# A change to a kernel

A Trainium2 kernel in raw Bass. Each change is traced through the code before it is run; then its result is given, and at the end why.

## The inputs

From the reference program:

~~~python
kernel_name = 'mk_flamingo_gated_d1_seqx_r8_a998d9'
~~~

The reference program's inputs, by name, type and shape:

~~~text
x: float32 [4, 256, 256]
ctx_1024: float32 [4, 256, 128]
g_xattn: float32 [1]
g_ffn: float32 [1]
L0_xattn_in_proj_w: float32 [256, 128]
L0_xattn_conv_w: float32 [256, 4]
L0_xattn_conv_b: float32 [256]
L0_xattn_x_proj_w: float32 [40, 256]
L0_xattn_dt_proj_w: float32 [256, 8]
L0_xattn_dt_proj_b: float32 [256]
L0_xattn_A_log: float32 [256, 16]
L0_xattn_D: float32 [256]
L0_ffn_gate_w: float32 [256, 8]
L0_ffn_w0: float32 [8, 256, 512]
L0_ffn_w1: float32 [8, 256, 512]
L0_ffn_wo: float32 [8, 512, 256]
L0_ffn_decoder_segment_ids: int32 [4, 256]
L0_ffn_decoder_positions: int32 [4, 256]
~~~

## The kernel

This version passes the check below. Parts that the changes do not touch are left out, as marked.

~~~python
from contextlib import ExitStack
import numpy as np
import concourse.bass as bass
from concourse import mybir
F32 = mybir.dt.float32
F32R = mybir.dt.float32r
I32 = mybir.dt.int32
U32 = mybir.dt.uint32
ALU = mybir.AluOpType
ACT = mybir.ActivationFunctionType
AX_X = mybir.AxisListType.X
P = 128
B, L, DX = 4, 256, 256
DM, DI, DS, DC, DR = 128, 256, 16, 4, 8
E, MH, TOPK = 8, 512, 2
TOK = B * L
NBLK = TOK // P
NQ = 2
QB = B // NQ
QT = QB * L
QBLK = QT // P
NT = NQ * DS * 2
SLOTS = (TOK * TOPK - E) // P + E
EPS = 1e-5
GATE_AT = (34, 35)
TURN_X_AT, X_OUT_AT, BASE_AT, BASE_OUT_AT = (10, 23), (16, 29), (17, 30), (23, 35)
TURN_GZ_AT, ROUTER_AT, RANKS_AT = 34, 40, 46
RESIDUAL_AT = (37, 38)
VARIANCE_AT = 39
RSTD_AT = 41
BEST_AT = 43
PLACE_AT = 49
ROOT_AT = 41
NORM_AT = (43, 45)
UNROLL = 6
WARM = (2, 3, 1)
SPLITS = tuple((w, e, k) for w, experts in ((1, range(6)), (0, range(E)), (1, range(6, E))) for e in experts for k in range(2))
SPLIT_AT = (4, 7, 10, 13, 16, 20, 24, 28, 32) + tuple(range(34, 64, 2))
POOL_SPLITS = 28
COLS = SLOTS + SLOTS % 2
BC_HI, BC_LO = 32, 64
RING = 4
C_RING = 4
def build(nc, x, ctx_1024, g_xattn, g_ffn, in_proj_w, conv_w, conv_b, x_proj_w, dt_proj_w, dt_proj_b,
          A_log, D, gate_w, w0, w1, wo, out):
    stack = ExitStack()
    with stack:
        def sb(name, shape, dt=F32):
            return stack.enter_context(nc.sbuf_tensor(name, shape, dt))
        def sem(name):
            return stack.enter_context(nc.semaphore(name))
# ... lines 52 to 54 left out
        WO = sb("WO", [P, E, 4, DX])
# ... lines 56 to 58 left out
        def early_part(n):
            taken[0] += n
            return early[:, taken[0] - n:taken[0]]
        ctx_sb = early_part(NBLK * DM).rearrange("p (t d) -> p t d", t=NBLK)
        ctxT = early_part(B * (L + DC - 1)).rearrange("p (b l) -> p b l", b=B)
        tapw = early_part(2 * DC * DM).rearrange("p (h k d) -> p h k d", h=2, k=DC)
# ... lines 65 to 74 left out
        BC = sb("BC", [P, NQ, QT], F32R)
# ... lines 76 to 78 left out
        delta_sb, du_sb = (in_WO(n).rearrange("p e k n -> p (e k n)").rearrange("p (q h t) -> p q h t", q=NQ, h=2) for n in (0, 1))
        zs = in_WO(2).rearrange("p e k n -> p (e k n)").rearrange("p (t d) -> p t d", t=NBLK)
        C_rep = in_WO(3).rearrange("p e k n -> p (e k n)").rearrange("p (r t) -> p r t", r=C_RING)
        sel = sb("sel", [P, 2 * DS], F32R)
        at_dA = nc.sbuf_base
        dA = sb("dA", [P, 2, QT])
# ... lines 85 to 89 left out
        u = sb("u", [P, NQ, 2, QT])
        xn = u[:, :, :, :].rearrange("p q h t -> p (q h t)").rearrange("p (t d) -> p t d", t=NBLK)
        xs = sb("xs", [P, NBLK, DX])
        ident = sb("ident", [P, P])
        ones = sb("ones", [P, P])
        before = sb("before", [P, P])
        Aneg = sb("Aneg", [P, 2, DS])
        xprojT = sb("xprojT", [P, 2, BC_LO + 2 * DS])
        dtw_sb = sb("dtw_sb", [P, 2, DR])
        dtwT = sb("dtwT", [DR, 2, P])
        convw = sb("convw", [P, 2, DC])
        cols = sb("cols", [P, 3, 2])
        scratch = sb("scratch", [1, 1])
        vec_rows = sb("vec_rows", [6, P])
        gates = sb("gates", [P, 2])
        tg = sb("tg", [P, 2])
        stats = sb("stats", [P, 2, NBLK, 6])
        mv = sb("mv", [P, 2, NBLK, 2])
        vare = sb("vare", [P, 2, NBLK])
        std = sb("std", [P, 2, NBLK])
        rstd = sb("rstd", [P, 2, NBLK])
        nmr = sb("nmr", [P, NBLK])
        gate_sb = sb("gate_sb", [P, 2, E])
        lg = sb("lg", [P, QT])
        xproj_sb = lg[0:DR + 2 * DS, 0:DX]
        ended = lg[:, 0:SLOTS * E].rearrange("p (s e) -> p s e", e=E)
        gc, gc_gz = sb("gc", [P, 2, E]), sb("gc_gz", [P, 2, E])
        base = sb("base", [P, NBLK, E])
        logits = sb("logits", [P, NBLK, E])
        top = sb("top", [P, NBLK, 8])
        topi = sb("topi", [P, NBLK, 8], U32)
        topf = sb("topf", [P, NBLK, TOPK])
        iota_e = sb("iota_e", [P, QBLK, E])
        result_id = sb("result_id", [P, NQ, TOPK, QBLK])
# ... lines 124 to 131 left out
        count = sb("count", [P, NQ, E])
        iota_k = sb("iota_k", [P, E, NBLK])
        over = sb("over", [P, E, NBLK])
        tiles = sb("tiles", [P, E])
        tile_end = sb("tile_end", [P, E])
# ... lines 137 to 151 left out
        x_at = sb("x_at", [P, COLS], U32)
        gap = sb("gap", [P, NBLK])
        egap = sb("egap", [P, NBLK])
        eden = sb("eden", [P, NBLK])
        wts = sb("wts", [P, NQ, TOPK, QBLK])
        w_at = sb("w_at", [P, COLS])
        sp_exp = [dA[:, h, :] for h in range(2)] + [tapwT[:, h, :, :].rearrange("p k e -> p (k e)") for h in range(2)]
        delta, du = ([t[:, q, h, :] for q in range(NQ) for h in range(2)] for t in (delta_sb, du_sb))
        hid = dA
        def overlay(name, shape, offset):
            return nc.alloc_sbuf_tensor_at(name, shape, F32R, offset=offset)
        x_tile = [hC[:, 0, i * DX:(i + 1) * DX] for i in range(2)]
        row_hot = overlay("row_hot", [P, NQ * TOPK * QBLK, P], at_states)
        slot_w = overlay("slot_w", [P, 2, NQ * TOPK * QBLK, COLS], at_dA)
        w_hi, w_lo = (overlay(name, [P, NQ * TOPK * QBLK], at_dA + (6 + i) * 512) for i, name in enumerate(("w_hi", "w_lo")))
        slot_id = overlay("slot_id", [P, NQ * TOPK * QBLK, COLS], at_hC + 2 * DX * 4)
        xT_hi_t = overlay("xT_hi", [P, 2, 2, P], at_states + QT * 4)
        xT_lo_t = overlay("xT_lo", [P, 2, 2, P], at_states)
        hidT_hi, hidT_lo = (overlay(n, [P, 4, P], at_states + b * QT * 4) for n, b in (("hidT_hi", 2), ("hidT_lo", 3)))
        WO_hi, WO_lo = (overlay(n, [P, 4, DX], at_u + b * 4 * DX * 4) for n, b in (("WO_hi", 0), ("WO_lo", 1)))
        xT_hi, xT_lo = ([t[:, i, :, :] for i in range(2)] for t in (xT_hi_t, xT_lo_t))
        W0_hi, W1_hi = overlay("W0_hi", [P, E, 2, MH], at_W0_hi), overlay("W1_hi", [P, E, 2, MH], at_W1_hi)
        W0_lo, W1_lo = overlay("W0_lo", [P, E, 2, MH], at_W), overlay("W1_lo", [P, E, 2, MH], at_W + E * 2 * MH * 4)
        y_tile = [lg[:, i * DX:(i + 1) * DX] for i in range(2)]
        dt_lo = xT[0:DR, :, :]
        PD = [stack.enter_context(nc.psum_tensor(f"PD{i}", [P, 512], F32)) for i in range(2)]
        PU = [stack.enter_context(nc.psum_tensor(f"PU{i}", [P, 512], F32)) for i in range(2)]
        PY = stack.enter_context(nc.psum_tensor("PY", [P, 2, QT], F32))
        PZ = [stack.enter_context(nc.psum_tensor(f"PZ{i}", [P, 512], F32)) for i in range(2)]
        bank = [PD[0][:, :], PD[1][:, :], PU[0][:, :], PU[1][:, :], PY[:, 0, :], PY[:, 1, :], PZ[0][:, :], PZ[1][:, :]]
        xprojT_ps = [bank[3][:, h * 64:h * 64 + DR + 2 * DS] for h in range(2)]
        dtwT_ps = [bank[3][0:DR, (h + 1) * P:(h + 2) * P] for h in range(2)]
        cols_ps = bank[3][:, 3 * P:3 * P + 6]
        gate_sum = bank[3][:, 3 * P + 8:3 * P + 8 + E]
        inwT_ps = bank[0][:, 0:2 * P]
        CONV = [bank[i] for i in (0, 1)]
        XI = [bank[i] for i in (2, 4)]
        XD = [bank[i][0:BC_LO + 2 * DS, :] for i in (5, 4)]
        DRAW = [bank[i] for i in (6, 7, 6, 7)]
        DEC, BCR = bank[0:2], bank[2:4]
        LOGITS, RANKS = ((bank[7], bank[7]), (bank[0], bank[1])), (bank[6], bank[2])
        TABLE, WARMED = bank[3], bank[4]
        x_rows = nc.dram_tensor("x_rows", [TOK, DX], F32, kind="Internal").ap()
        ld = {n: sem("ld_" + n) for n in ("ctx", "inw", "convw", "small", "x", "gates", "w", "wo")}
        consts = sem("consts")
        tapw_ok, ctxT_ps, ctxT_ok, tapT_ps, tapT_ok = map(sem, ("tapw_ok", "ctxT_ps", "ctxT_ok", "tapT_ps", "tapT_ok"))
        smallT_ps, small_ok, Aexp_ok, Aneg_ok, sel_ok = map(sem, ("smallT_ps", "small_ok", "Aexp_ok", "Aneg_ok", "sel_ok"))
        tanh_ok, stats_ok, std_ok, rstd_ok, zs_ok = map(sem, ("tanh_ok", "stats_ok", "std_ok", "rstd_ok", "zs_ok"))
        inwT_ps_ok, inwT_ok, xi_ps = map(sem, ("inwT_ps_ok", "inwT_ok", "xi_ps"))
        taps_ok = [sem("taps_ok0"), sem("taps_ok1")]
        conv_ps, u_ok, xd_ps, dt_ok, bc_hi, bc_lo, draw_ps, abs_ok, relu_ok, sp_exp_ok, sp_ln_ok, one_plus, rest_ok, base_ok = map(
            sem, ("conv_ps", "u_ok", "xd_ps", "dt_ok", "bc_hi", "bc_lo", "draw_ps", "abs_ok", "relu_ok", "sp_exp_ok", "sp_ln_ok",
                  "one_plus", "rest_ok", "base_ok"))
        delta_ok, du_ok = sem("delta_ok"), sem("du_ok")
        dec_clear, b_ps, c_ps, c_ok = sem("dec_clear"), sem("b_ps"), sem("c_ps"), sem("c_ok")
        skip_ok, gz_ok, turned_ps = sem("skip_ok"), sem("gz_ok"), sem("turned_ps")
        exp_done, dbu_done, scan_done, hc_done, y_done = map(sem, ("exp_done", "dbu_done", "scan_done", "hc_done", "y_done"))
        row_f_ok = sem("row_f_ok")
        x_stored, row_hot_ok, slot_id_ok, table_ps, y_at_ok, x_at_ok = map(
            sem, ("x_stored", "row_hot_ok", "slot_id_ok", "table_ps", "y_at_ok", "x_at_ok"))
        x2_ok, stats2_ok, std2_ok, rstd2_ok, xn_ok, logit_ps = map(
            sem, ("x2_ok", "stats2_ok", "std2_ok", "rstd2_ok", "xn_ok", "logit_ps"))
        gc_ok, xT_turned, xT_kept, base_ps, base_kept = map(
            sem, ("gc_ok", "xT_turned", "xT_kept", "base_ps", "base_kept"))
        route, mask_ok, rank_ps, rank_out, egap_ok, slots_ok = map(
            sem, ("route", "mask_ok", "rank_ps", "rank_out", "egap_ok", "slots_ok"))
        W_hi_ok, W_lo_pool, W_lo_dve, xT_split = map(sem, ("W_hi_ok", "W_lo_pool", "W_lo_dve", "xT_split"))
        w_hi_ok, w_lo_ok = sem("w_hi_ok"), sem("w_lo_ok")
        gap_ok, cols_ok, table_set = sem("gap_ok"), sem("cols_ok"), sem("table_set")
        x_in = [sem("x_in0"), sem("x_in1")]
        xT_ps, xT_ok, g_ps, u_ps, silu_ok, hid_ok, hidT_ps, hidT_ok, hidT_split, WO_ok, WO_split, y_ps, y_sb = map(
            sem, ("xT_ps", "xT_ok", "g_ps", "u_ps", "silu_ok", "hid_ok", "hidT_ps", "hidT_ok", "hidT_split", "WO_ok", "WO_split",
                  "y_ps", "y_sb"))
        y_out = [sem("y_out0"), sem("y_out1")]
        slot_hot_ok, wts_ok, slot_w_ok, w_at_ps, w_at_ok = map(sem, ("slot_hot_ok", "wts_ok", "slot_w_ok", "w_at_ps", "w_at_ok"))
        stored = sem("stored")
        block = stack.enter_context(nc.Block())
        def whole_part(i):
            w, e, k = SPLITS[i]
            return (W0, W1)[w][:, e, k, :]
        def hi_part(i):
            w, e, k = SPLITS[i]
            return (W0_hi, W1_hi)[w][:, e, k, :]
        def lo_part(i):
            w, e, k = SPLITS[i]
            return (W0_lo, W1_lo)[w][:, e, k, :]
        def rows_hot(eng, q):
            n = TOPK * QBLK
            rf = row_f[:, q, :, :].rearrange("p k t -> p (k t)").rearrange("p (n o) -> p n o", o=1).to_broadcast((P, n, P))
            ri = iota_row[:, :].rearrange("p (o r) -> p o r", o=1).to_broadcast((P, n, P))
            eng.wait_ge(row_f_ok, q + 1)
            eng.tensor_tensor(row_hot[:, q * n:(q + 1) * n, :], ri, rf, ALU.is_equal).then_inc(row_hot_ok, 1)
        def delta_and_du(eng, c):
            eng.wait_ge(sp_ln_ok, c + 1)
            eng.wait_ge(base_ok, c + 1)
            eng.tensor_tensor(delta[c], sp_ln[c], sp_rest[c], ALU.add).then_inc(delta_ok, 1)
            eng.wait_ge(delta_ok, c + 1)
            eng.tensor_tensor(du[c], delta[c], u[:, c // 2, c % 2, :], ALU.mult).then_inc(du_ok, 1)
        @block.sync
        def _(sp):
# ... lines 252 to 260 left out
            def store_rows(q):
                sp.wait_ge(xn_ok, QBLK * (q + 1))
                sp.dma_start(x_rows[q * QT:(q + 1) * QT, :].rearrange("(t p) d -> p t d", p=P),
                             xn[:, q * QBLK:(q + 1) * QBLK, :]).then_inc(x_stored, 16)
                sp.wait_ge(x2_ok, (q + 1) * QB)
                sp.dma_start(out[q * QT:(q + 1) * QT, :].rearrange("(t p) d -> p t d", p=P),
                             xs[:, q * QBLK:(q + 1) * QBLK, :]).then_inc(stored, 16)
            def load_WO(n):
                for e in range(2 * n, 2 * n + 2):
                    sp.dma_start(WO[:, e, :, :], wo[e].rearrange("(k p) n -> p k n", p=P)).then_inc(ld["wo"], 16)
# ... lines 271 to 283 left out
        def _(pool):
# ... lines 285 to 289 left out
            pool.wait_ge(consts, 2)
            pool.tensor_tensor(sel[:, :], ident[:, BC_HI:BC_HI + 2 * DS], ident[:, BC_LO:BC_LO + 2 * DS], ALU.add).then_inc(sel_ok, 1)
            pool.memset(ones[:, :], 1.0).then_inc(consts, 1)
            pool.memset(before[:, :], 1.0).then_inc(consts, 1)
# ... lines 294 to 297 left out
            pool.memset(carry[:, :, 0:1], 0.0).then_inc(consts, 1)
            for tab, pattern in ((iota_e, [[0, QBLK], [1, E]]), (iota_c, [[0, 1], [1, COLS]]), (iota_k, [[0, E], [P, NBLK]]),
                                 (iota_s, [[1, SLOTS], [0, E]])):
                pool.iota(tab[:, :, :], pattern=pattern, base=0, channel_multiplier=0,
# ... lines 302 to 308 left out
            def softplus_base(c):
                pool.wait_ge(relu_ok, c + 1)
                pool.wait_ge(rest_ok, c + 1)
                pool.tensor_tensor(sp_rest[c], sp_relu[c], sp_rest[c], ALU.subtract).then_inc(base_ok, 1)
            def lower(i):
                pool.wait_ge(W_hi_ok, i + 1)
                pool.tensor_tensor(lo_part(i), whole_part(i), hi_part(i), ALU.subtract).then_inc(W_lo_pool, 1)
            def times_C(at, end):
                for n in range(at, end):
                    pair = n // 2
                    pool.wait_ge(c_ok, pair + 1)
                    pool.wait_ge(scan_done, n + 1)
                    if n >= 2:
                        pool.wait_ge(y_done, n - 1)
                    pool.tensor_tensor(hC[:, n % 2, :], states[:, n % RING, :], C_rep[:, pair % C_RING, :], ALU.mult).then_inc(hc_done, 1)
                    if n in SPLIT_AT:
                        lower(SPLIT_AT.index(n))
# ... lines 326 to 336 left out
            def x_gather(s):
                if s >= 2:
                    pool.wait_ge(xT_ps, s - 1)
                pool.indirect_dma_start(out=x_tile[s % 2], out_offset=None, in_=x_rows,
                                        in_offset=bass.IndirectOffsetOnAxis(ap=x_at[:, s:s + 1], axis=0)).then_inc(x_in[s % 2], 16)
            for s in range(4):
                x_gather(s)
            pool.wait_ge(stored, 16 * NQ)
            for s in range(SLOTS):
                if s + 4 < SLOTS:
                    x_gather(s + 4)
                if s:
                    pool.wait_ge(y_out[1 - s % 2], 16 * ((s + 1) // 2))
                pool.wait_ge(y_sb, s + 1)
                pool.indirect_dma_start(out=out, out_offset=bass.IndirectOffsetOnAxis(ap=y_at[:, s:s + 1], axis=0),
                                        in_=y_tile[s % 2], in_offset=None, compute_op=ALU.add).then_inc(y_out[s % 2], 16)
        @block.scalar
        def _(act):
            for v, vec in enumerate((conv_b, dt_proj_b, D)):
                act.dma_start(vec_rows[2 * v:2 * v + 2, :], vec.rearrange("(h p) -> h p", p=P)).then_inc(ld["small"], 16)
            act.dma_start(xproj_sb[:, :], x_proj_w).then_inc(ld["small"], 16)
            act.dma_start(dtw_sb[:, :, :], dt_proj_w.rearrange("(h p) r -> p h r", p=P)).then_inc(ld["small"], 16)
            act.dma_start(Aneg[:, :, :], A_log.rearrange("(h p) n -> p h n", p=P)).then_inc(ld["small"], 16)
            act.dma_start(gate_sb[:, :, :], gate_w.rearrange("(k p) e -> p k e", p=P)).then_inc(ld["small"], 16)
            for i, gv in enumerate((g_xattn, g_ffn)):
                act.dma_start(gates[:, i:i + 1], gv.rearrange("(a n) -> a n", a=1).to_broadcast((P, 1))).then_inc(ld["gates"], 16)
            act.wait_ge(inwT_ps_ok, 1)
            act.activation(inwT, inwT_ps, ACT.Copy).then_inc(inwT_ok, 1)
            for h in range(2):
                act.wait_ge(tapT_ps, h + 1)
                act.activation(tapwT[:, h, :, :].rearrange("p k e -> p (k e)"), bank[6 + h], ACT.Copy).then_inc(tapT_ok, 1)
            act.wait_ge(ld["gates"], 32)
            act.activation(tg[:, :], gates[:, :], ACT.Tanh).then_inc(tanh_ok, 1)
            act.wait_ge(stats_ok, NBLK * 2 + 1)
            act.activation(std[:, 0, :], vare[:, 0, :], ACT.Sqrt).then_inc(std_ok, 1)
            act.wait_ge(cols_ok, 1)
            def normed(blocks):
                act.wait_ge(rstd2_ok, 2 * (blocks[-1] // QBLK + 1))
                for i in blocks:
                    act.activation(xn[:, i, :], xs[:, i, :], ACT.Identity, bias=nmr[:, i:i + 1],
                                   scale=rstd[:, 1, i:i + 1]).then_inc(xn_ok, 1)
            def x_out(q):
                for k in range(2):
                    act.wait_ge(xT_turned, 2 * q + k + 1)
                    if q:
                        act.wait_ge(base_ps, q)
                    act.activation(xT[:, k, :], PZ[k][:, :], ACT.Copy).then_inc(xT_kept, 1)
            def base_out(q):
                act.wait_ge(base_ps, q + 1)
                act.activation(base[:, q * QBLK:(q + 1) * QBLK, :].rearrange("p t e -> p (t e)"), PZ[0][:, 0:QBLK * E], ACT.Copy).then_inc(base_kept, 1)
            def upper(i):
                act.activation(hi_part(i), whole_part(i), ACT.Copy).then_inc(W_hi_ok, 1)
            def silu_u(c):
                q, h = divmod(c, 2)
                if q:
                    act.wait_ge(taps_ok[h], DC)
                else:
                    act.wait_ge(conv_ps, c + 1)
                act.activation(u[:, q, h, :], u[:, q, h, :] if q else CONV[c], ACT.Silu, bias=cols[:, 0, h:h + 1]).then_inc(u_ok, 1)
            def silu_z(i):
                act.activation(zs[:, i, :], xs[:, i, :], ACT.Silu, bias=nmr[:, i:i + 1],
                               scale=rstd[:, 0, i:i + 1]).then_inc(zs_ok, 1)
            act.wait_ge(rstd_ok, 2)
            for i in range(2):
                silu_z(i)
            silu_u(0)
            for i in range(2, 7):
                silu_z(i)
            for c in range(1, 2 * NQ):
                silu_u(c)
            silu_z(7)
            act.preload_act_table_set("natural_log_exp_and_others")
            act.wait_ge(ld["small"], 16 * 7)
            act.activation(Aneg[:, :, :], Aneg[:, :, :], ACT.Exp).then_inc(Aexp_ok, 1)
            def magnitude(c):
                act.wait_ge(relu_ok, c + 1)
                act.activation(sp_exp[c], DRAW[c], ACT.Abs, bias=cols[:, 1, c % 2:c % 2 + 1]).then_inc(abs_ok, 1)
            def exponent(c):
                act.wait_ge(abs_ok, c + 1)
                act.activation(sp_exp[c], sp_exp[c], ACT.Exp, scale=-1.0).then_inc(sp_exp_ok, 1)
            def logarithm(c):
                act.wait_ge(sp_exp_ok, c + 1)
                act.activation(sp_ln[c], sp_exp[c], ACT.Ln, bias=1.0).then_inc(sp_ln_ok, 1)
            def rows_hi(q):
                act.wait_ge(dt_ok, q + 1)
                act.wait_ge(consts, 3)
                act.activation(BC[0:BC_LO + 2 * DS, q, :], XD[q], ACT.Copy).then_inc(bc_hi, 1)
            def decay(at, end):
                for n in range(at, end):
                    q, pair, h = n // (2 * DS), n // 2, n % 2
                    if n in X_OUT_AT:
                        x_out(X_OUT_AT.index(n))
                    if n in BASE_OUT_AT:
                        base_out(BASE_OUT_AT.index(n))
                    if n in SPLIT_AT:
                        if n == SPLIT_AT[0]:
                            act.wait_ge(ld["w"], 16 * 2 * E)
                        if SPLITS[SPLIT_AT.index(n)] == (0, 0, 0):
                            act.wait_ge(delta_ok, 2 * NQ)
                            act.wait_ge(sp_ln_ok, 2 * NQ)
                        upper(SPLIT_AT.index(n))
                    if h == 0:
                        act.wait_ge(c_ps, pair + 1)
                        if pair >= C_RING:
                            act.wait_ge(hc_done, 2 * (pair - C_RING + 1))
                        act.activation(C_rep[:, pair % C_RING, :], BCR[(pair + 1) % 2], ACT.Copy).then_inc(c_ok, 1)
                    act.wait_ge(delta_ok, 2 * q + h + 1)
                    if n >= 2:
                        act.wait_ge(scan_done, n - 1)
                    act.activation(DEC[n % 2].rearrange("p (b l) -> p b l", b=QB)[:, :, 1:L],
                                   delta[2 * q + h].rearrange("p (b l) -> p b l", b=QB)[:, :, 1:L],
                                   ACT.Exp, scale=Aneg[:, h, pair % DS:pair % DS + 1]).then_inc(exp_done, 1)
            def root(q):
                act.wait_ge(stats2_ok, (q + 1) * (2 * QBLK + 1))
                act.activation(std[:, 1, q * QBLK:(q + 1) * QBLK], vare[:, 1, q * QBLK:(q + 1) * QBLK], ACT.Sqrt).then_inc(std2_ok, 1)
            rows_hi(0)
            rows_hi(1)
            magnitude(0)
            magnitude(1)
            exponent(0)
            exponent(1)
            logarithm(0)
            logarithm(1)
            act.wait_ge(Aneg_ok, 1)
            act.wait_ge(dec_clear, 2)
            decay(0, 4)
            magnitude(2)
            decay(4, 5)
            magnitude(3)
            decay(5, 6)
            exponent(2)
            decay(6, 7)
            exponent(3)
            decay(7, 8)
            logarithm(2)
            decay(8, 9)
            logarithm(3)
            decay(9, ROOT_AT)
            root(0)
            act.preload_act_table_set("natural_log_exp_and_others")
            decay(ROOT_AT, NORM_AT[0])
            normed((0, 1))
            decay(NORM_AT[0], NORM_AT[1])
            normed((2, 3))
            decay(NORM_AT[1], NT)
            act.wait_ge(exp_done, NT)
            act.activation(scratch[:, :], std[0:1, 0, 0:1], ACT.Sqrt).then_inc(table_set, 1)
            act.wait_ge(b_ps, NT // 2)
            act.wait_ge(c_ps, NT // 2)
            for i in range(len(SPLIT_AT), len(SPLITS)):
                upper(i)
            root(1)
            normed(range(QBLK, NBLK))
            act.wait_ge(gap_ok, 1)
            act.activation(egap[:, :], gap[:, :], ACT.Exp).then_inc(egap_ok, 1)
            act.wait_ge(table_set, 1)
            act.activation(scratch[:, :], std[0:1, 0, 0:1], ACT.Silu).then_inc(table_set, 1)
            act.wait_ge(ld["wo"], 16 * E)
            act.wait_ge(x_stored, 16 * NQ)
            def xT_out(s, i):
                act.wait_ge(xT_ps, s + 1)
                if not (isinstance(s, int) and s < 2):
                    act.wait_ge(u_ps, s - 1)
                act.activation(xT_hi[i].rearrange("p k t -> p (k t)"), bank[6][:, i * DX:(i + 1) * DX], ACT.Copy).then_inc(xT_ok, 1)
            def silu(s, i):
                act.wait_ge(g_ps, s + 1)
                if not (isinstance(s, int) and s < 2):
                    act.wait_ge(hidT_ps, s - 1)
                act.activation(hid[:, i, :], bank[i][:, :], ACT.Silu).then_inc(silu_ok, 1)
            def hidT_out(s, i):
                act.wait_ge(hidT_ps, s + 1)
                if not (isinstance(s, int) and s < 1):
                    act.wait_ge(y_ps, s)
                act.activation(hidT_hi[:, :, :].rearrange("p k t -> p (k t)"), bank[4 + i], ACT.Copy).then_inc(hidT_ok, 1)
            def WO_out(s):
                expert = act.value_load(slot_tab[0:1, bass.ds(s, 1)], min_val=0, max_val=E - 1)
                if not (isinstance(s, int) and s < 1):
                    act.wait_ge(y_ps, s)
                for h in range(2):
                    cut = slice(2 * h, 2 * h + 2)
                    act.activation(WO_hi[:, cut, :].rearrange("p k n -> p (k n)"),
                                   WO[:, bass.ds(expert, 1), cut, :].rearrange("p o k n -> p (o k n)"), ACT.Copy).then_inc(WO_ok, 1)
            def y_out_of_bank(s, i, reused):
                act.wait_ge(y_ps, s + 1)
                if reused is not None:
                    act.wait_ge(y_out[i], reused)
                act.activation(y_tile[i], bank[7][:, i * DX:(i + 1) * DX], ACT.Copy,
                               scale=w_at[:, bass.ds(s, 1)]).then_inc(y_sb, 1)
            def expert_tile(s, i, reused):
                hidT_out(s, i)
                if not (isinstance(s, int) and s + 2 >= SLOTS):
                    xT_out(s + 2, i)
                if not (isinstance(s, int) and s < 1):
                    y_out_of_bank(s - 1, 1 - i, reused)
                if not (isinstance(s, int) and s + 1 >= SLOTS):
                    silu(s + 1, 1 - i)
                    WO_out(s + 1)
# ... lines 534 to 548 left out
        def _(pe):
            pe.wait_ge(consts, 3)
            pe.wait_ge(ld["ctx"], 16)
            for t in range(NBLK):
                pe.transpose(bank[4 + t // 4][:, (t % 4) * P:(t % 4 + 1) * P], ctx_sb[:, t, :], ident[:, :]).then_inc(ctxT_ps, 1)
            pe.wait_ge(ld["inw"], 16)
# ... lines 555 to 564 left out
            for h in range(2):
                pe.matmul(XI[h].rearrange("p (b l) -> p b l", b=QB), inwT[:, h * P:(h + 1) * P], ctxT[:, QB:, DC - 1:],
                          start=True, stop=True).then_inc(xi_ps, 1)
            pe.wait_ge(ld["small"], 16 * 7)
            for h in range(2):
                pe.transpose(xprojT_ps[h], xproj_sb[:, h * P:(h + 1) * P], ident[0:DR + 2 * DS, 0:DR + 2 * DS])
                pe.transpose(dtwT_ps[h], dtw_sb[:, h, :], ident[:, :])
            pe.wait_ge(consts, 4)
            for k in range(2):
                pe.matmul(gate_sum, ones[:, :], gate_sb[:, k, :], start=(k == 0), stop=(k == 1))
            pe.transpose(cols_ps, vec_rows[:, :], ident[0:6, 0:6]).then_inc(smallT_ps, 1)
            for h in range(2):
                pe.wait_ge(tapT_ok, h + 1)
                for k in range(DC):
                    mm = pe.matmul(CONV[h].rearrange("p (b l) -> p b l", b=QB), tapwT[:, h, k, :],
                                   ctxT[:, 0:QB, k:k + L], start=(k == 0), stop=(k == DC - 1))
                mm.then_inc(conv_ps, 1)
            def x_dbl(q):
                for h in range(2):
                    mm = pe.matmul(XD[q], xprojT[:, h, :], u[:, q, h, :], start=(h == 0), stop=(h == 1))
                mm.then_inc(xd_ps, 1)
            def delta_raw(q):
                pe.wait_ge(dt_ok, q + 1)
                for h in range(2):
                    if q:
                        pe.wait_ge(abs_ok, h + 1)
                    pe.matmul(DRAW[2 * q + h], dtwT[:, h, :], dt_lo[:, q, :], start=True, stop=True).then_inc(draw_ps, 1)
            pe.wait_ge(small_ok, 4)
            pe.wait_ge(u_ok, 2)
            x_dbl(0)
            pe.wait_ge(u_ok, 4)
            x_dbl(1)
            delta_raw(0)
            def spread_B(pair):
                pe.wait_ge(bc_lo, pair // DS + 1)
                if pair:
                    pe.wait_ge(c_ok, pair)
                pe.matmul(BCR[pair % 2], sel[:, pair % DS:pair % DS + 1].to_broadcast((P, P)), BC[:, pair // DS, :], start=True, stop=True).then_inc(b_ps, 1)
            def spread_C(pair):
                pe.wait_ge(bc_lo, pair // DS + 1)
                if pair:
                    pe.wait_ge(dbu_done, 2 * pair)
                pe.matmul(BCR[(pair + 1) % 2], sel[:, DS + pair % DS:DS + pair % DS + 1].to_broadcast((P, P)), BC[:, pair // DS, :], start=True, stop=True).then_inc(c_ps, 1)
            def sum_states(n):
                q, m, h = n // (2 * DS), n // 2 % DS, n % 2
                pe.wait_ge(hc_done, n + 1)
                if q and m == 0:
                    pe.wait_ge(gz_ok, h + 1)
                pe.matmul(PY[:, h, :], ident[:, :], hC[:, n % 2, :], start=(m == 0), stop=(m == DS - 1)).then_inc(y_done, 1)
            def through(at, end):
                for n in range(at, end):
                    ahead = n // 2 + 2
                    if ahead < NT // 2 and n % 2 == 0:
                        spread_C(ahead)
                    sum_states(n)
                    if ahead + 1 < NT // 2 and n % 2 == 0:
                        spread_B(ahead + 1)
            def turn_x(q):
                if q:
                    pe.wait_ge(base_kept, q)
                else:
                    pe.wait_ge(abs_ok, 2 * NQ)
                for k in range(2):
                    for r in range(QBLK):
                        mm = pe.transpose(PZ[k][:, r * P:(r + 1) * P], xs[:, q * QBLK + r, k * P:(k + 1) * P], ident[:, :])
                    mm.then_inc(xT_turned, 1)
            def base_logits(q):
                pe.wait_ge(xT_kept, 2 * q + 2)
                pe.wait_ge(gc_ok, 1)
                for r in range(QBLK):
                    for k in range(2):
                        mm = pe.matmul(PZ[0][:, r * E:(r + 1) * E], xT[:, k, r * P:(r + 1) * P], gc[:, k, :], start=(k == 0), stop=(k == 1))
                mm.then_inc(base_ps, 1)
# ... lines 638 to 649 left out
            def router(q):
                pe.wait_ge(gc_ok, 2)
                for h in range(2):
                    pe.wait_ge(gz_ok, 2 * q + h + 1)
                    if not q:
                        pe.wait_ge(x2_ok, QB)
                    for r in range(QBLK):
                        at = h * 64 + r * E
                        mm = pe.matmul(LOGITS[q][h][:, at:at + E], zs[:, q * QBLK + 2 * (r // 2) + h, r % 2 * P:(r % 2 + 1) * P],
                                       gc_gz[:, h, :], start=True, stop=True)
                    mm.then_inc(logit_ps, 1)
            def ranks(q):
                pe.wait_ge(mask_ok, q + 1)
                m = mask[:, q, :, :].rearrange("p t e -> p (t e)")
                pe.matmul(RANKS[q][:, 0:QBLK * E], before[:, :], m, start=True, stop=True)
                pe.matmul(RANKS[q][:, 64:64 + QBLK * E], ones[:, :], m, start=True, stop=True).then_inc(rank_ps, 1)
# ... lines 666 to 669 left out
            spread_B(1)
            delta_raw(1)
            spread_C(1)
            spread_B(2)
# ... lines 674 to 688 left out
            def keep_warm(n):
                for _ in range(n):
                    pe.matmul(WARMED, ident[:, :], W1_hi[:, 0, 0, :].bitcast(F32), start=True, stop=True)
# ... lines 692 to 713 left out
            def x_turn(s, i, loaded):
                pe.wait_ge(x_in[i], loaded)
                if not (isinstance(s, int) and s < 1):
                    pe.wait_ge(xT_split, s)
                for k in range(2):
                    mm = pe.transpose(bank[6][:, i * DX + k * P:i * DX + (k + 1) * P], x_tile[i][:, k * P:(k + 1) * P], ident[:, :])
                mm.then_inc(xT_ps, 1)
            def product(hi, lo, dest, i, expert, done):
                terms = [(x, w, k) for x, w in ((xT_hi, hi), (xT_hi, lo), (xT_lo, hi)) for k in range(2)]
                for n, (x, w, k) in enumerate(terms):
                    mm = pe.matmul(dest[i][:, :], x[i][:, k, :], w[:, bass.ds(expert, 1), k, :].rearrange("p o m -> p (o m)"),
                                   start=(n == 0), stop=(n == len(terms) - 1))
                mm.then_inc(done, 1)
            def gate(s, i, expert):
                pe.wait_ge(xT_split, s + 1)
                if not (isinstance(s, int) and s < 2):
                    pe.wait_ge(silu_ok, s - 1)
                product(W0_hi, W0_lo, bank[0:2], i, expert, g_ps)
            def up(s, i, expert):
                if not (isinstance(s, int) and s < 2):
                    pe.wait_ge(hid_ok, s - 1)
                product(W1_hi, W1_lo, bank[2:4], i, expert, u_ps)
            def hid_turn(s, i):
                pe.wait_ge(hid_ok, s + 1)
                if isinstance(s, int) and s < 2:
                    pe.wait_ge(w_at_ok, 2)
                else:
                    pe.wait_ge(hidT_split, s - 1)
                for k in range(4):
                    mm = pe.transpose(bank[4 + i][:, k * P:(k + 1) * P], hid[:, i, k * P:(k + 1) * P], ident[:, :])
                mm.then_inc(hidT_ps, 1)
# ... lines 745 to 758 left out
            def expert_of(s):
                return pe.value_load(slot_tab[0:1, bass.ds(s, 1)], min_val=0, max_val=E - 1)
            def step(s, i, loaded, turn=True, nxt=True):
                if nxt:
                    follows = expert_of(s + 1)
                if turn:
                    x_turn(s + 2, i, loaded)
                hid_turn(s, i)
                if nxt:
                    gate(s + 1, 1 - i, follows)
                    up(s + 1, 1 - i, follows)
                down(s, i)
# ... lines 771 to 786 left out
        def _(dve):
# ... lines 788 to 796 left out
            dve.wait_ge(ld["x"], 16)
            for i in range(NBLK):
                dve.bn_stats(stats[:, 0, i, :], xs[:, i, :]).then_inc(stats_ok, 1)
            dve.wait_ge(stats_ok, NBLK)
            for i in range(NBLK):
                dve.bn_aggr(mv[:, 0, i, :], stats[:, 0, i, :]).then_inc(stats_ok, 1)
            dve.wait_ge(stats_ok, 2 * NBLK)
            dve.tensor_scalar(vare[:, 0, :], mv[:, 0, :, 1], EPS, None, ALU.add).then_inc(stats_ok, 1)
            def tap(h, back):
                q_u = u[:, 1, h, :].rearrange("p (b l) -> p b l", b=QB)
                xi = XI[h].rearrange("p (b l) -> p b l", b=QB)
                w = convw[:, h, DC - 1 - back:DC - back]
                if back == 0:
                    dve.wait_ge(xi_ps, h + 1)
                    dve.tensor_scalar(q_u, xi, w, None, ALU.mult).then_inc(taps_ok[h], 1)
                else:
                    dve.wait_ge(taps_ok[h], back)
                    dve.scalar_tensor_tensor(out=q_u[:, :, back:], in0=xi[:, :, 0:L - back], scalar=w, in1=q_u[:, :, back:],
                                             op0=ALU.mult, op1=ALU.add).then_inc(taps_ok[h], 1)
            tap(0, 0)
            tap(1, 0)
            dve.wait_ge(std_ok, 1)
            dve.reciprocal(rstd[:, 0, :], std[:, 0, :]).then_inc(rstd_ok, 1)
            dve.wait_ge(rstd_ok, 1)
            dve.scalar_tensor_tensor(out=nmr[:, :], in0=mv[:, 0, :, 0], scalar=-1.0, in1=rstd[:, 0, :],
                                     op0=ALU.mult, op1=ALU.mult).then_inc(rstd_ok, 1)
            dve.wait_ge(smallT_ps, 1)
            dve.tensor_copy(cols[:, :, :].rearrange("p v h -> p (v h)"), cols_ps).then_inc(cols_ok, 1)
            dve.memset(xprojT[:, :, DR:BC_HI], 0.0).then_inc(small_ok, 1)
            for h in range(2):
                dve.tensor_copy(xprojT[:, h, 0:DR], xprojT_ps[h][:, 0:DR])
                src = xprojT_ps[h][:, DR:DR + 2 * DS].rearrange("p (o n) -> p o n", o=1).to_broadcast((P, 2, 2 * DS))
                dve.tensor_copy(xprojT[:, h, BC_HI:].rearrange("p (r n) -> p r n", r=2), src).then_inc(small_ok, 1)
            dve.tensor_copy(dtwT[:, :, :].rearrange("r h e -> r (h e)"), bank[3][0:DR, P:3 * P]).then_inc(small_ok, 1)
            for back in range(1, DC):
                for h in range(2):
                    tap(h, back)
            dve.scalar_tensor_tensor(out=gc[:, :, :], in0=gate_sum.rearrange("p (o e) -> p o e", o=1).to_broadcast((P, 2, E)), scalar=-1.0 / DX,
                                     in1=gate_sb[:, :, :], op0=ALU.mult, op1=ALU.add).then_inc(gc_ok, 1)
            dve.wait_ge(gc_ok, 1)
            dve.tensor_scalar(gc_gz[:, :, :], gc[:, :, :], tg[:, 0:1], None, ALU.mult).then_inc(gc_ok, 1)
            def dt_out(q):
                dve.wait_ge(xd_ps, q + 1)
                dve.tensor_copy(dt_lo[:, q, :], XD[q][0:DR, :]).then_inc(dt_ok, 1)
            def rows_lo(q):
                dve.wait_ge(bc_hi, q + 1)
                rows = slice(BC_LO, BC_LO + 2 * DS)
                dve.tensor_tensor(BC[rows, q, :], XD[q][rows, :], BC[rows, q, :], ALU.subtract).then_inc(bc_lo, 1)
            def relu(c):
                dve.wait_ge(draw_ps, c + 1)
                dve.tensor_scalar(sp_relu[c], DRAW[c], cols[:, 1, c % 2:c % 2 + 1], 0.0, ALU.add, ALU.max).then_inc(relu_ok, 1)
            def rounding(c):
                dve.wait_ge(sp_exp_ok, c + 1)
                dve.tensor_scalar(sp_rest[c], sp_exp[c], 1.0, None, ALU.add).then_inc(one_plus, 1)
                dve.wait_ge(one_plus, c + 1)
                dve.scalar_tensor_tensor(out=sp_rest[c], in0=sp_rest[c], scalar=1.0, in1=sp_exp[c],
                                         op0=ALU.subtract, op1=ALU.subtract).then_inc(rest_ok, 1)
            dt_out(0)
            dt_out(1)
            relu(0)
            relu(1)
            rows_lo(0)
            dve.wait_ge(Aexp_ok, 1)
            dve.tensor_scalar(Aneg[:, :, :], Aneg[:, :, :], -1.0, None, ALU.mult).then_inc(Aneg_ok, 1)
            rows_lo(1)
            for i in range(2):
                dve.memset(DEC[i].rearrange("p (b l) -> p b l", b=QB)[:, :, 0:1], 0.0).then_inc(dec_clear, 1)
            rounding(0)
            rounding(1)
            delta_and_du(dve, 0)
            delta_and_du(dve, 1)
            def drive(n):
                q, pair, h = n // (2 * DS), n // 2, n % 2
                dve.wait_ge(b_ps, pair + 1)
                dve.wait_ge(du_ok, 2 * q + h + 1)
                if n >= RING:
                    dve.wait_ge(hc_done, n - RING + 1)
                dve.tensor_tensor(states[:, n % RING, :], BCR[pair % 2], du[2 * q + h], ALU.mult).then_inc(dbu_done, 1)
            def scan(n):
                dve.wait_ge(exp_done, n + 1)
                dve.wait_ge(dbu_done, n + 1)
                dve.tensor_tensor_scan(states[:, n % RING, :], DEC[n % 2], states[:, n % RING, :], 0.0,
                                       ALU.mult, ALU.add).then_inc(scan_done, 1)
            def through(at, end):
                for n in range(at, end):
                    if n + 1 < NT:
                        drive(n + 1)
                    scan(n)
            def gated(q, h, it):
                dve.wait_ge(y_done, NT // NQ * q + 2 * DS - 1 + h)
                if it:
                    dve.wait_ge(gz_ok, it)
                yb = PY[:, bass.ds(h, 1), :].rearrange("p o t -> p (o t)")
                uh = u[:, q, bass.ds(h, 1), :].rearrange("p o t -> p (o t)")
                dve.scalar_tensor_tensor(out=yb, in0=uh, scalar=cols[:, 2, bass.ds(h, 1)], in1=yb,
                                         op0=ALU.mult, op1=ALU.add).then_inc(skip_ok, 1)
                dve.wait_ge(skip_ok, it + 1)
                zh = zs[:, :, :].rearrange("p (r h) l -> p h r l", h=2)[:, bass.ds(h, 1), 2 * q:2 * q + 2, :].rearrange("p o r l -> p (o r) l")
                dve.tensor_tensor(zh, yb.rearrange("p (r l) -> p r l", r=QB), zh, ALU.mult).then_inc(gz_ok, 1)
            def residual(q, r):
                b = q * QB + r
                dve.wait_ge(turned_ps, b + 1)
                xb = xs[:, 2 * b:2 * b + 2, :].rearrange("p t d -> p (t d)")
                dve.scalar_tensor_tensor(out=xb, in0=PZ[r][:, :], scalar=tg[:, 0:1], in1=xb,
                                         op0=ALU.mult, op1=ALU.add).then_inc(x2_ok, 1)
                dve.wait_ge(x2_ok, b + 1)
                for i in range(2 * b, 2 * b + 2):
                    dve.bn_stats(stats[:, 1, i, :], xs[:, i, :]).then_inc(stats2_ok, 1)
            def variance(q):
                base = q * (2 * QBLK + 1)
                cut = slice(q * QBLK, (q + 1) * QBLK)
                dve.wait_ge(stats2_ok, base + QBLK)
                for i in range(q * QBLK, (q + 1) * QBLK):
                    dve.bn_aggr(mv[:, 1, i, :], stats[:, 1, i, :]).then_inc(stats2_ok, 1)
                dve.wait_ge(stats2_ok, base + 2 * QBLK)
                dve.tensor_scalar(vare[:, 1, cut], mv[:, 1, cut, 1], EPS, None, ALU.add).then_inc(stats2_ok, 1)
            def normed(q):
                cut = slice(q * QBLK, (q + 1) * QBLK)
                dve.wait_ge(std2_ok, q + 1)
                dve.reciprocal(rstd[:, 1, cut], std[:, 1, cut]).then_inc(rstd2_ok, 1)
                dve.wait_ge(rstd2_ok, 2 * q + 1)
                dve.scalar_tensor_tensor(out=nmr[:, cut], in0=mv[:, 1, cut, 0], scalar=-1.0, in1=rstd[:, 1, cut],
                                         op0=ALU.mult, op1=ALU.mult).then_inc(rstd2_ok, 1)
            steps = [0]
            def link(ins):
                ins.then_inc(route, 1)
                steps[0] += 1
                dve.wait_ge(route, steps[0])
# ... lines 925 to 951 left out
            def mark(ins):
                ins.then_inc(route, 1)
                steps[0] += 1
                return steps[0]
            def need(step):
                dve.wait_ge(route, step)
            def places(q):
# ... lines 959 to 980 left out
                if last:
                    need(counted)
                    cnt = count[:, 1, :].rearrange("p (e o) -> p e o", o=1).to_broadcast((P, E, NBLK))
                    exceeded = mark(dve.tensor_tensor(over[:, :, :], cnt, iota_k[:, :, :], ALU.is_gt))
                need(before_block)
# ... lines 986 to 995 left out
                    need(tiled)
                    ends = mark(dve.tensor_tensor_scan(tile_end[:, :], ones[:, 0:E], tiles[:, :], 0.0, ALU.mult, ALU.add))
                need(chosen)
                flat = lambda t: t[:, q, :, :].rearrange("p k t -> p (k t)")
                summed = mark(dve.tensor_reduce(flat(rank_f), hot_q.rearrange("p k t e -> p (k t) e"), AX_X, ALU.add))
                if last:
                    need(ends)
                    starts = mark(dve.tensor_tensor(first_slot[:, :], tile_end[:, :], tiles[:, :], ALU.subtract))
                need(summed)
                whole = mark(dve.tensor_copy(rank_i[:, q, :, :], rank_f[:, q, :, :]))
                if last:
                    need(starts)
                    hot_n = hot[:, :, :, :, :].rearrange("p q k t e -> p (q k t) e")
                    first = mark(dve.tensor_tensor(first_of[:, :, :], hot_n, first_slot[:, :].rearrange("p (o e) -> p o e", o=1).to_broadcast((P, n, E)), ALU.mult))
                need(whole)
                in_tile = mark(dve.tensor_scalar(row_i[:, q, :, :], rank_i[:, q, :, :], P - 1, None, ALU.bitwise_and))
                before_it = mark(dve.tensor_scalar(tile_i[:, q, :, :], rank_i[:, q, :, :], P.bit_length() - 1, None, ALU.logical_shift_right))
                if last:
                    need(first)
                    slots = mark(dve.tensor_reduce(slot_of[:, :], first_of[:, :, :], AX_X, ALU.add))
                need(before_it)
                before_it = mark(dve.tensor_copy(rank_f[:, q, :, :], tile_i[:, q, :, :]))
                dve.tensor_copy(row_f[:, q, :, :], row_i[:, q, :, :]).then_inc(row_f_ok, 1)
                if last:
                    need(max(slots, before_it))
                    link(dve.tensor_tensor(slot_of[:, :], slot_of[:, :], of_n(rank_f), ALU.add))
                    wide = lambda t: t.rearrange("p (n o) -> p n o", o=1).to_broadcast((P, n, COLS))
                    dve.tensor_tensor(slot_w[:, 0, :, :], iota_c[:, :, :].to_broadcast((P, n, COLS)), wide(slot_of[:, :]), ALU.is_equal).then_inc(slot_hot_ok, 1)
                    dve.wait_ge(slot_hot_ok, 1)
                    dve.tensor_tensor(slot_id[:, :, :], slot_w[:, 0, :, :].bitcast(F32), wide(of_n(result_id)), ALU.mult).then_inc(slot_id_ok, 1)
            drive(0)
            through(0, 2)
            relu(2)
            through(2, 3)
            relu(3)
            through(3, 8)
            rounding(2)
            through(8, 9)
            rounding(3)
            through(9, 14)
            delta_and_du(dve, 2)
            through(14, 16)
            delta_and_du(dve, 3)
            through(16, GATE_AT[0])
            gated(0, 0, 0)
            through(GATE_AT[0], GATE_AT[1])
            gated(0, 1, 1)
            through(GATE_AT[1], RESIDUAL_AT[0])
            residual(0, 0)
            through(RESIDUAL_AT[0], RESIDUAL_AT[1])
            residual(0, 1)
            through(RESIDUAL_AT[1], VARIANCE_AT)
            variance(0)
            through(VARIANCE_AT, RSTD_AT)
            normed(0)
            through(RSTD_AT, BEST_AT)
            best_two(0)
            through(BEST_AT, PLACE_AT)
            places(0)
            through(PLACE_AT, NT)
            gated(1, 0, 2)
            gated(1, 1, 3)
# ... lines 1058 to 1097 left out
            def split_x(s, i):
                dve.wait_ge(xT_ok, s + 1)
                dve.tensor_tensor(xT_lo[i].rearrange("p k t -> p (k t)"), bank[6][:, i * DX:(i + 1) * DX],
                                  xT_hi[i].rearrange("p k t -> p (k t)"), ALU.subtract).then_inc(xT_split, 1)
            def hidden(s, i):
                dve.wait_ge(silu_ok, s + 1)
                dve.wait_ge(u_ps, s + 1)
                dve.tensor_tensor(hid[:, i, :], bank[2 + i][:, :], hid[:, i, :], ALU.mult).then_inc(hid_ok, 1)
            def split_hidT(s, i):
                dve.wait_ge(hidT_ok, s + 1)
                dve.tensor_tensor(hidT_lo[:, :, :].rearrange("p k t -> p (k t)"), bank[4 + i],
                                  hidT_hi[:, :, :].rearrange("p k t -> p (k t)"), ALU.subtract).then_inc(hidT_split, 1)
            def split_WO(s):
                expert = dve.value_load(slot_tab[0:1, bass.ds(s, 1)], min_val=0, max_val=E - 1)
                for h in range(2):
                    cut = slice(2 * h, 2 * h + 2)
                    dve.wait_ge(WO_ok, 2 * s + h + 1)
                    dve.tensor_tensor(WO_lo[:, cut, :].rearrange("p k n -> p (k n)"),
                                      WO[:, bass.ds(expert, 1), cut, :].rearrange("p o k n -> p (o k n)"),
                                      WO_hi[:, cut, :].rearrange("p k n -> p (k n)"), ALU.subtract).then_inc(WO_split, 1)
# ... lines 1118 to 1138 left out
INPUTS = ("x", "ctx_1024", "g_xattn", "g_ffn", "L0_xattn_in_proj_w", "L0_xattn_conv_w", "L0_xattn_conv_b",
          "L0_xattn_x_proj_w", "L0_xattn_dt_proj_w", "L0_xattn_dt_proj_b", "L0_xattn_A_log", "L0_xattn_D",
          "L0_ffn_gate_w", "L0_ffn_w0", "L0_ffn_w1", "L0_ffn_wo")
def kernel(**inputs):
# ... lines 1143 to 1146 left out
    for name in INPUTS:
        a = np.ascontiguousarray(inputs[name])
        arrays["in_" + name] = a
        args.append(nc.dram_tensor("in_" + name, a.shape, mybir.dt.from_np(a.dtype), kind="ExternalInput").ap())
    out = nc.dram_tensor("out", (TOK + P, DX), F32, kind="ExternalOutput").ap()
# ... lines 1152 to 1155 left out
~~~

## The check

Each version is built for the chip and then run in the instruction-level simulator with its race detector on. The run must end, and the outputs must be finite and agree with the reference within bounds. A version can fail by a data race, a semaphore race, a deadlock, NaN or inf, wrong values, a read of memory that it has not written, or a refusal by the build. The simulator fills memory that was never written with NaN and refuses most reads of bytes that still belong to an earlier tile. The race detector takes semaphore waits and drains, with what follows from them, as order. Queue order serves between TensorE's matmuls and transposes, except in the row-tile case below; on another engine it does not order a compute instruction's write after an earlier compute instruction's read, whatever the distance. It also counts as data races, when nothing orders them, two engines on one PSUM bank and 32-partition quadrant, reads included; two matmuls from different row tiles of one tiling mode into one bank and quadrant; and two Pool instructions in which different Q7 cores both read or both write the same 16 partitions, the cores being counted from each operand's start partition. A wait on an engine's compute instruction covers its earlier compute instructions. Most reads of SBUF or PSUM bytes last written under another tensor's name are refused, padding included.

## Change 1, to the kernel above

~~~diff
--- before.py
+++ after.py
@@ -185,8 +185,8 @@
         gate_sum = bank[3][:, 3 * P + 8:3 * P + 8 + E]
         inwT_ps = bank[0][:, 0:2 * P]
         CONV = [bank[i] for i in (0, 1)]
-        XI = [bank[i] for i in (2, 4)]
-        XD = [bank[i][0:BC_LO + 2 * DS, :] for i in (5, 4)]
+        XI = [bank[i] for i in (2, 5)]
+        XD = [bank[i][0:BC_LO + 2 * DS, :] for i in (4, 5)]
         DRAW = [bank[i] for i in (6, 7, 6, 7)]
         DEC, BCR = bank[0:2], bank[2:4]
         LOGITS, RANKS = ((bank[7], bank[7]), (bank[0], bank[1])), (bank[6], bank[2])
@@ -218,6 +218,7 @@
         W_hi_ok, W_lo_pool, W_lo_dve, xT_split = map(sem, ("W_hi_ok", "W_lo_pool", "W_lo_dve", "xT_split"))
         w_hi_ok, w_lo_ok = sem("w_hi_ok"), sem("w_lo_ok")
         gap_ok, cols_ok, table_set = sem("gap_ok"), sem("cols_ok"), sem("table_set")
+        silu_table = sem("silu_table")
         x_in = [sem("x_in0"), sem("x_in1")]
         xT_ps, xT_ok, g_ps, u_ps, silu_ok, hid_ok, hidT_ps, hidT_ok, hidT_split, WO_ok, WO_split, y_ps, y_sb = map(
             sem, ("xT_ps", "xT_ok", "g_ps", "u_ps", "silu_ok", "hid_ok", "hidT_ps", "hidT_ok", "hidT_split", "WO_ok", "WO_split",
@@ -369,7 +370,6 @@
             act.activation(tg[:, :], gates[:, :], ACT.Tanh).then_inc(tanh_ok, 1)
             act.wait_ge(stats_ok, NBLK * 2 + 1)
             act.activation(std[:, 0, :], vare[:, 0, :], ACT.Sqrt).then_inc(std_ok, 1)
-            act.wait_ge(cols_ok, 1)
             def normed(blocks):
                 act.wait_ge(rstd2_ok, 2 * (blocks[-1] // QBLK + 1))
                 for i in blocks:
@@ -388,6 +388,7 @@
                 act.activation(hi_part(i), whole_part(i), ACT.Copy).then_inc(W_hi_ok, 1)
             def silu_u(c):
                 q, h = divmod(c, 2)
+                act.wait_ge(cols_ok, 1)
                 if q:
                     act.wait_ge(taps_ok[h], DC)
                 else:
@@ -396,15 +397,15 @@
             def silu_z(i):
                 act.activation(zs[:, i, :], xs[:, i, :], ACT.Silu, bias=nmr[:, i:i + 1],
                                scale=rstd[:, 0, i:i + 1]).then_inc(zs_ok, 1)
+            act.activation(scratch[:, :], std[0:1, 0, 0:1], ACT.Silu).then_inc(silu_table, 1)
+            silu_u(0)
             act.wait_ge(rstd_ok, 2)
-            for i in range(2):
-                silu_z(i)
-            silu_u(0)
-            for i in range(2, 7):
+            for i in range(3):
                 silu_z(i)
             for c in range(1, 2 * NQ):
                 silu_u(c)
-            silu_z(7)
+            for i in range(3, NBLK):
+                silu_z(i)
             act.preload_act_table_set("natural_log_exp_and_others")
             act.wait_ge(ld["small"], 16 * 7)
             act.activation(Aneg[:, :, :], Aneg[:, :, :], ACT.Exp).then_inc(Aexp_ok, 1)
@@ -450,13 +451,13 @@
                 act.wait_ge(stats2_ok, (q + 1) * (2 * QBLK + 1))
                 act.activation(std[:, 1, q * QBLK:(q + 1) * QBLK], vare[:, 1, q * QBLK:(q + 1) * QBLK], ACT.Sqrt).then_inc(std2_ok, 1)
             rows_hi(0)
-            rows_hi(1)
             magnitude(0)
             magnitude(1)
             exponent(0)
             exponent(1)
             logarithm(0)
             logarithm(1)
+            rows_hi(1)
             act.wait_ge(Aneg_ok, 1)
             act.wait_ge(dec_clear, 2)
             decay(0, 4)
@@ -480,6 +481,7 @@
             normed((2, 3))
             decay(NORM_AT[1], NT)
             act.wait_ge(exp_done, NT)
+            act.wait_ge(silu_table, 1)
             act.activation(scratch[:, :], std[0:1, 0, 0:1], ACT.Sqrt).then_inc(table_set, 1)
             act.wait_ge(b_ps, NT // 2)
             act.wait_ge(c_ps, NT // 2)
@@ -592,9 +594,9 @@
             pe.wait_ge(small_ok, 4)
             pe.wait_ge(u_ok, 2)
             x_dbl(0)
+            delta_raw(0)
             pe.wait_ge(u_ok, 4)
             x_dbl(1)
-            delta_raw(0)
             def spread_B(pair):
                 pe.wait_ge(bc_lo, pair // DS + 1)
                 if pair:
@@ -852,19 +854,16 @@
                 dve.scalar_tensor_tensor(out=sp_rest[c], in0=sp_rest[c], scalar=1.0, in1=sp_exp[c],
                                          op0=ALU.subtract, op1=ALU.subtract).then_inc(rest_ok, 1)
             dt_out(0)
-            dt_out(1)
             relu(0)
             relu(1)
             rows_lo(0)
             dve.wait_ge(Aexp_ok, 1)
             dve.tensor_scalar(Aneg[:, :, :], Aneg[:, :, :], -1.0, None, ALU.mult).then_inc(Aneg_ok, 1)
-            rows_lo(1)
             for i in range(2):
                 dve.memset(DEC[i].rearrange("p (b l) -> p b l", b=QB)[:, :, 0:1], 0.0).then_inc(dec_clear, 1)
             rounding(0)
             rounding(1)
-            delta_and_du(dve, 0)
-            delta_and_du(dve, 1)
+            dt_out(1)
             def drive(n):
                 q, pair, h = n // (2 * DS), n // 2, n % 2
                 dve.wait_ge(b_ps, pair + 1)
@@ -1023,7 +1022,10 @@
                     dve.tensor_tensor(slot_w[:, 0, :, :], iota_c[:, :, :].to_broadcast((P, n, COLS)), wide(slot_of[:, :]), ALU.is_equal).then_inc(slot_hot_ok, 1)
                     dve.wait_ge(slot_hot_ok, 1)
                     dve.tensor_tensor(slot_id[:, :, :], slot_w[:, 0, :, :].bitcast(F32), wide(of_n(result_id)), ALU.mult).then_inc(slot_id_ok, 1)
+            delta_and_du(dve, 0)
             drive(0)
+            delta_and_du(dve, 1)
+            rows_lo(1)
             through(0, 2)
             relu(2)
             through(2, 3)
~~~

### Trace

1. The hunks, in order.
 - `XI` moves from banks (2, 4) to (2, 5), and `XD` from (5, 4) to (4, 5).
 - A semaphore `silu_table` is added.
 - ScalarE loses `act.wait_ge(cols_ok, 1)` after the first Sqrt; `silu_u` gains it.
 - ScalarE gains a Silu from `std[0:1, 0, 0:1]` into `scratch`. `silu_u(0)` now precedes the `rstd_ok` wait, and the `silu_z` calls are split 3 and 5.
 - `rows_hi(1)` moves behind `logarithm(1)`.
 - `act.wait_ge(silu_table, 1)` is added before the late scratch Sqrt.
 - TensorE issues `delta_raw(0)` before `x_dbl(1)`.
 - VectorE moves `dt_out(1)` behind the two roundings, `delta_and_du` 0 and 1 around `drive(0)`, and `rows_lo(1)` behind them.

2. Banks for XI. Does XI[1] in bank 5 overwrite the ctx transposes? Blocks 4 to 7 are transposed into bank 5, and they are batches 2 and 3. The XI matmuls read `ctxT[:, QB:, ...]`, the same batches, so their data must have left bank 5 first. The wait itself is in the left-out lines before the loop. XI[0] already read those batches in the passing order, and it precedes XI[1].

3. Banks for XD. `x_dbl(0)` writes bank 4 after `u_ok` 2, which follows `conv_ps`. The conv matmuls read batches 0 and 1, whose source was bank 4, so it was emptied. `x_dbl(1)` writes bank 5 after `u_ok` 4. `silu_u(2)` and `silu_u(3)` each wait for `taps_ok[h]` at `DC` = 4, so the last read of XI[1] is over. This closes on `pe.wait_ge(u_ok, 4)`.

4. PY covers banks 4 and 5. Can `sum_states(0)` or `sum_states(1)` meet a late reader of XD? `sum_states(0)` waits for `hc_done` 1, which Pool gives after `scan_done` 1. VectorE issues `rows_lo(1)` before `scan(0)`, and a wait on a scan covers the earlier VectorE instructions. `rows_lo(1)` itself waited for `bc_hi` 2, so both ScalarE reads of XD are over too. It closes for both banks.

5. Deadlock around the new order.
 - `dt_out(0)` gives `dt_ok` 1; `delta_raw(0)` waits for that, then fills banks 6 and 7; `relu(0)` and `relu(1)` follow.
 - ScalarE runs `rows_hi(0)` on `dt_ok` 1, magnitudes on `relu_ok` 1 and 2, then exponents and logarithms.
 - VectorE rounds on `sp_exp_ok` 1 and 2, then `dt_out(1)` waits for `xd_ps` 2. TensorE reaches `x_dbl(1)` once `u_ok` is 4, with no need of the roundings.
 - `rows_hi(1)` waits for `dt_ok` 2, and comes before `decay(0, 4)`. `delta_and_du(dve, 0)` needs `sp_ln_ok` 1 and Pool's `base_ok` 1, both reachable.
 - `drive(0)` needs `b_ps` 1; `spread_B(0)` is in left-out lines, and by its body needs only `bc_lo` 1, which `rows_lo(0)` gave. `rows_lo(1)` needs `bc_hi` 2, which is given before any decay.
 - `delta_raw(1)` needs `dt_ok` 2 and `abs_ok` 2; both are given. There is no cycle.

6. Does `drive(0)`, now before `delta_and_du(dve, 1)`, damage softplus operands? It writes `states[:, 0, :]`. The placement of `sp_ln` and `sp_rest` is left out. The guard before `upper` of SPLITS (0, 0, 0), waiting for `delta_ok` 4 and `sp_ln_ok` 4, suggests the W0_hi region instead. No printed line shows an overlap with states.

7. The DEC memsets on banks 0 and 1 follow the `Aexp_ok` wait. That Exp is issued after every `silu_u`, so the CONV reads are covered. BC for q = 1 is first read by TensorE at pair 16, after `bc_lo` 2. Pairs 0 to 15 read q = 0 only. Both close.

8. `cols_ok`: `silu_u` uses `cols[:, 0, ...]` and now waits itself. `magnitude` uses `cols` later on the same queue, after the wait. `silu_z` uses `nmr` and `rstd`, and `rstd_ok` 2 stands before the first one. This closes.

9. The new dummy activation. After the change ScalarE issues, with only function definitions between:
 `act.activation(std[:, 0, :], vare[:, 0, :], ACT.Sqrt).then_inc(std_ok, 1)`
 `act.activation(scratch[:, :], std[0:1, 0, 0:1], ACT.Silu).then_inc(silu_table, 1)`.
 The first writes `std` on partitions 0 to 127, columns 0 to 7 of half 0. The second reads partition 0, column 0. Is there a wait between them? ScalarE never waits for `std_ok`; only VectorE does, before its reciprocal. The removed `act.wait_ge(cols_ok, 1)` used to stand exactly there. VectorE increments `cols_ok` after its `std_ok` wait, so that wait would have ordered the Sqrt. It now sits in `silu_u`, behind the dummy.

10. Could queue order on ScalarE serve? The Trainium skill's Vector engine page says a same-engine read-after-write with no semaphore is unsafe, and its measurement includes a ScalarE result read stale by the next ScalarE instruction. The check gives queue order only to TensorE. The kernel itself waits in such places: `exponent` waits for `abs_ok`, `logarithm` for `sp_exp_ok`.

11. Could the switch from the sqrt set to the silu set act as a drain? The late pair Sqrt then Silu into `scratch` also changes sets, and the kernel puts `act.wait_ge(table_set, 1)` between them. No printed line places an explicit drain between the new pair. Nothing closes this read.

12. The write to `scratch`: the later Sqrt into `scratch` waits for `silu_table` 1, so write after write is closed. That semaphore orders nothing before the dummy. The value in `scratch` feeds no output, so numbers would not change; the fault is only in the order.

13. Forecast: banks, counts and progress close. The certain fault, on every schedule, is the unordered read of `std[0:1, 0, 0:1]` by the dummy Silu right after the Sqrt that writes it, and it comes early in the program. A data race report is expected. The residual doubt is whether the table change between them is taken as a drain.

Verdict before the run: it fails with a data race (chance of passing: 12 in 100).

### Result

The version failed with a data race.

~~~text
RaceCondition: Single-core race (core 0)
READ(std) without proper synchronization with prior op WRITE(std) which is Activation instruction #14, but this READ is only synchronized with Activation instructions through #0.
Prior Instruction I-683 : ACT Activation wait:S[stats_ok]>=17 out=[dt.float32@std_set:[[16, 128], [1, 8]]] in=[dt.float32@vare_set:[[16, 128], [1, 8]], 0, 1, 0] func=ActivationFunctionType.Sqrt  update:S[std_ok]++1
Current Instruction I-684 : ACT Activation out=[dt.float32@scratch_set:[[1, 1], [1, 1]]] in=[dt.float32@std_set:[[16, 1], [1, 1]], 0, 1, 0] func=ActivationFunctionType.Silu  update:S[silu_table]++1
~~~

## Trying a fix

Step 9 found it: I-684, the Silu into `scratch`, reads `std` directly behind I-683, the Sqrt that writes it. Synchronization through #0 does not cover #14. The repair waits for `std_ok` 1 before the Silu; restoring the `cols_ok` wait would undo its intended move.

~~~diff
--- before.py
+++ after.py
@@ -398,4 +398,5 @@
                 act.activation(zs[:, i, :], xs[:, i, :], ACT.Silu, bias=nmr[:, i:i + 1],
                                scale=rstd[:, 0, i:i + 1]).then_inc(zs_ok, 1)
+            act.wait_ge(std_ok, 1)
             act.activation(scratch[:, :], std[0:1, 0, 0:1], ACT.Silu).then_inc(silu_table, 1)
             silu_u(0)
~~~

The Sqrt itself raises `std_ok` to 1, its only increment, so the wait orders the read and can always be met. The late Sqrt into `scratch` already waits for `silu_table`. The remaining risk is a fault that the early report hid: the moved banks, or `rows_hi(1)` and `dt_out(1)` in their new places, against left-out waits. The printed waits close those exchanges, so passing is likely. Chance of passing: 88 in 100.

The patched version passed the check.

The run confirms that the added wait closes the report and that no second fault stood behind it; the patched version was not run on a chip. The patch cures the fault and keeps every hunk. The sentence that the printed waits close those exchanges said too much: the reuse of banks 4 and 5 also rests on left-out copies of the ctx transposes, so there only the passing run bears the order out. The dummy could instead read `gates[0:1, 0:1]`, which `act.wait_ge(ld["gates"], 32)` already covers; that is untried.

## Why change 1 failed

The rule comes from the stated check: a read after a write on ScalarE needs a semaphore wait or a drain. The removed wait, left in its old place, would have ordered the new read, because VectorE raises `cols_ok` after its own `dve.wait_ge(std_ok, 1)`.

On a chip the outputs would not be harmed by this pair (not run): no printed line reads `scratch`, which the Silu only fills to bring in its table, so a stale input spoils nothing.

The trace in hindsight. Step 9 decided it, and step 12 rightly saw that `silu_table` orders only the later write to `scratch`.

The doubt of steps 11 and 13, whether the table change counts as a drain, is settled for the checker: it does not.

Steps 2 and 3 rested on the left-out copies from banks 5 and 4, step 5 partly on the unseen `spread_B(0)` call, and step 6 on a guess about `sp_ln` and `sp_rest`. The patched version keeps these arrangements and passes.

To carry over. When a wait is moved and a table-loading activation is put in its old place, check whether that wait also ordered the new activation's input after the ScalarE instruction that writes it. A dummy read whose result is unused still needs that order under this race detector.
